# A change to a kernel

A Trainium2 kernel in raw Bass. Each change is traced through the code before it is run; then its result is given, and at the end why.

## The inputs

The reference program's inputs, by name, type and shape:

~~~text
L0_attn_hidden_states: float32 [4, 512, 512]
L0_attn_attention_mask: int32 [2, 1024]
L0_attn_ln_g: float32 [512]
L0_attn_ln_b: float32 [512]
L0_attn_Wq: float32 [512, 512]
L0_attn_bq: float32 [512]
L0_attn_Wqa: float32 [512, 512]
L0_attn_bqa: float32 [512]
L0_attn_Wk: float32 [512, 512]
L0_attn_bk: float32 [512]
L0_attn_Wka: float32 [512, 512]
L0_attn_bka: float32 [512]
L0_attn_Wv: float32 [512, 512]
L0_attn_bv: float32 [512]
L0_ffn_gate_w: int32 [2048, 512]
L0_ffn_gate_scale: float32 [2048]
L0_ffn_up_w: int32 [2048, 512]
L0_ffn_up_scale: float32 [2048]
L0_ffn_down_w: int32 [512, 2048]
L0_ffn_down_scale: float32 [512]
L1_attn_Wq: float32 [512, 2048]
L1_attn_Wk: float32 [512, 2048]
L1_attn_Wv: float32 [512, 2048]
L1_attn_Wz: float32 [512, 2048]
L1_attn_Wa: float32 [512, 16]
L1_attn_Wb: float32 [512, 16]
L1_attn_conv_q_w: float32 [2048, 4]
L1_attn_conv_k_w: float32 [2048, 4]
L1_attn_conv_v_w: float32 [2048, 4]
L1_attn_norm_w: float32 [2048]
L1_attn_Wout: float32 [2048, 512]
L1_ffn_Wg: float32 [8, 512, 512]
L1_ffn_Wu: float32 [8, 512, 512]
L1_ffn_Wd: float32 [8, 512, 512]
L1_ffn_Wr: float32 [512, 8]
L1_ffn_temperature: float32 [1]
~~~

## The kernel

This version passes the check below. Parts that the changes do not touch are left out, as marked.

~~~python
import math
from contextlib import ExitStack, contextmanager
import numpy as np
import concourse.bass as bass
from concourse import mybir
F32 = mybir.dt.float32
F32R = mybir.dt.float32r
I32 = mybir.dt.int32
ALU = mybir.AluOpType
ACT = mybir.ActivationFunctionType
AX = mybir.AxisListType
P = 128
BATCH, SEQ, HID = 4, 512, 512
TOK = BATCH * SEQ
KC = HID // P
NTT = TOK // P
TPB = SEQ // P
# ... lines 18 to 27 left out
def product(pe, out, left, right, first=True, last=True):
    n = len(left)
    for k in range(n):
# ... lines 31 to 33 left out
        done = pe.matmul(out, ll, rh, start=False, stop=last and k == n - 1)
# ... lines 35 to 44 left out
def wait_apart(eng, sem, value):
    eng.wait_ge(sem, value)
    if not isinstance(value, int):
        eng.nop(nofuse=True)
class Chain:
    def __init__(self, eng, sem, base=0, apart=False):
        self.eng, self.sem, self.n, self.base, self.apart = eng, sem, 0, base, apart
    def link(self, ins):
        ins.then_inc(self.sem, 1)
        self.n += 1
        (wait_apart if self.apart else type(self.eng).wait_ge)(self.eng, self.sem, self.base + self.n)
# ... lines 56 to 59 left out
class Norm(Part):
    def __init__(self, nc, ctx, name, mem, rows=None, banks=None, normalise=True, rms=None, store=None):
        sem = Sems(nc, name)
        self.mem, self.normalise, self.turn, self.rms, self.store = mem, normalise, banks is not None, rms, store
# ... lines 64 to 68 left out
        if rms:
# ... lines 70 to 72 left out
            self.s_root = sem("root")
            self.s_res = sem("res")
# ... lines 75 to 81 left out
        self.s_turn = sem("turn")
# ... lines 83 to 87 left out
    def load(self, sp, g):
        for t in range(TPB):
            sp.dma_start(self.res[t], self.saved[:, bass.ds((g * TPB + t) * HID, HID)]).then_inc(self.s_res, 16)
# ... lines 91 to 93 left out
    def sync(self, sp):
# ... lines 95 to 98 left out
        if self.store is not None:
# ... lines 100 to 104 left out
            sp.wait_ge(self.s_store, 16 * BATCH)
    def statistics(self, dve, g):
        if self.rms:
            wait_apart(dve, self.s_res, (g + 1) * (16 * TPB))
            for t in range(TPB):
                dve.scalar_tensor_tensor(self.row(g, t), self.row(g, t), self.ms[:, bass.ds(g * TPB + t, 1)],
                                         self.res[t], op0=ALU.mult, op1=ALU.add).then_inc(self.s_sum, 1)
# ... lines 112 to 118 left out
        dve.tensor_scalar(self.std[:, :], self.mv[:, :, 1], LN_EPS, None, ALU.add).then_inc(self.s_var, 1)
    def normalised(self, dve, g, t, out):
        return dve.tensor_scalar(out, self.row(g, t), self.mv[:, t, 0:1], self.rstd[:, t:t + 1],
                                 ALU.subtract, ALU.mult)
# ... lines 123 to 127 left out
    def vector(self, dve):
        dve.sem_inc(self.s_lo, TPB)
        if self.rms:
            dve.tensor_reduce(self.ms[:, :], self.ssum.rearrange("p (j h) -> p j h", h=HEADS), AX.X,
                              ALU.add).then_inc(self.s_ms, 1)
            dve.wait_ge(self.s_ms, 1)
            dve.tensor_scalar(self.ms[:, :], self.ms[:, :], 1.0 / (HEADS * HDIM), RMS_EPS,
                              ALU.mult, ALU.add).then_inc(self.s_ms, 1)
# ... lines 136 to 146 left out
        with dve.Fori(0, BATCH - 1) as g:
# ... lines 148 to 156 left out
        for t in range(TPB):
            remainder(BATCH - 1, t)
# ... lines 159 to 163 left out
    def root(self, pool, g):
        wait_apart(pool, self.s_var, g + 1)
        pool.tensor_tensor(self.rstd[:, :], self.std[:, :], self.mem["minus_half"][:, 0:TPB],
                           ALU.pow).then_inc(self.s_std, 1)
    def gpsimd(self, pool):
# ... lines 169 to 172 left out
        if self.normalise:
            with pool.Fori(0, BATCH) as g:
                self.root(pool, g)
    def scalar(self, act):
        if self.turn:
            with act.Fori(0, BATCH) as g:
# ... lines 179 to 184 left out
    def tensor(self, pe):
        if self.turn:
            with pe.Fori(0, BATCH) as g:
# ... lines 188 to 195 left out
def gated_units(nc, name, mem, w_gate, w_up, w_down, units, before, name_after, scales=None, expert_weight=None,
                store=None):
    x_tok, xT_hi, xT_lo = mem["x_tok"], mem["xT_hi"], mem["xT_lo"]
    quantised = scales is not None
    with phase(nc) as ctx:
        sem = Sems(nc, name)
        def sb(what, shape, dt=F32):
            return ctx.enter_context(nc.sbuf_tensor(f"{name}_{what}", shape, dt))
        def bank(what):
            return ctx.enter_context(nc.psum_tensor(f"{name}_{what}", [P, 512], F32))
# ... lines 206 to 220 left out
        G = [bank(f"G{r}") for r in range(2)]
        U = [bank(f"U{r}") for r in range(2)]
        D = [bank(f"D{r}") for r in range(TPB)]
# ... lines 224 to 232 left out
        s_hhi = sem("hhi")
        s_hlo = sem("hlo")
# ... lines 235 to 241 left out
        after = Norm(nc, ctx, name_after, mem, store=store)
        NB = 2
        CH = FPU * BATCH
        def rotated(eng, before, body):
            before()
            with eng.Fori(0, units // 2 - 1) as i:
                body(i, False)
            body(units // 2 - 1, True)
        def weight_split_hi(act, pair, u, p):
            for m in range(3):
                if quantised:
                    act.wait_ge(s_deq, u * 3 + (m + 1))
                elif m == 0:
                    act.wait_ge(s_raw[p], pair * 48 + 48)
                act.activation(w_hi[p][m][:, :], flat[p][m], ACT.Copy).then_inc(s_whi, 1)
        with nc.Block() as block:
            @block.sync
            def _(sp):
                if quantised:
                    for t, src in ((scale_gate, scales[0]), (scale_up, scales[1]), (scale_down, scales[2])):
                        sp.dma_start(t[:, :], src).then_inc(s_const, 16)
                def load(u, p):
                    for m, w in enumerate((w_gate, w_up, w_down)):
                        src = w[u, :, :] if isinstance(u, int) else w[bass.ds(u, 1), :, :].rearrange("a p n -> (a p) n")
                        sp.dma_start(raw[p][m][:, :], src).then_inc(s_raw[p], 16)
# ... lines 267 to 273 left out
                with sp.Fori(1, units // 2) as i:
# ... lines 275 to 279 left out
            def _(pe):
                for part in ahead:
                    part.tensor(pe)
                pe.sem_inc(s_ahead, 1)
                pe.sem_inc(s_d, 2 * TPB)
                def gate_up(u, t, p):
# ... lines 286 to 288 left out
                    for f in range(FPU):
# ... lines 290 to 292 left out
                        for m, (out, done) in enumerate(((G, s_g), (U, s_u))):
# ... lines 294 to 296 left out
                            product(pe, out[f][:, :], left, right).then_inc(done, 1)
                def down(u, t, p):
                    s = u * BATCH + t
                    pe.wait_ge(s_hlo, s * FPU + 2 + FPU)
                    for tt in range(TPB):
                        pe.wait_ge(s_acc, s * TPB + (tt + 1))
                        at = slice(tt * P, (tt + 1) * P)
                        left = [(in_hi[t % 2][:, f, at], in_lo[t % 2][:, f, at]) for f in range(FPU)]
# ... lines 305 to 307 left out
                def body(i, last):
                    steps = [(2 * i + p, t, p) for p in range(2) for t in range(BATCH)]
                    for n, step in enumerate(steps):
# ... lines 311 to 314 left out
                        down(*step)
                rotated(pe, lambda: gate_up(0, 0, 0), body)
            @block.scalar
            def _(act):
# ... lines 319 to 326 left out
                def step(u, t, p):
                    for f in range(FPU):
                        r = u * CH + (t * FPU + f)
                        act.wait_ge(s_g, r + 1)
                        wait_apart(act, s_h, r + 1)
                        if quantised:
                            sc = scale_gate[:, bass.ds(u * FPU + f, 1)]
                            act.activation(gated[f][:, :], G[f][:, :], ACT.Silu, scale=sc).then_inc(s_silu, 1)
                        else:
                            act.activation(gated[f][:, :], G[f][:, :], ACT.Silu).then_inc(s_silu, 1)
                        act.wait_ge(s_h, r + 3)
                        act.wait_ge(s_d, (u * BATCH + t) * TPB + TPB)
                        act.activation(in_hi[t % 2][:, f, :], inner[f][:, :], ACT.Copy).then_inc(s_hhi, 1)
                def body(i, last):
                    for p in range(2):
                        for t in range(BATCH):
                            step(2 * i + p, t, p)
                            if t == 1 and not (last and p):
                                act.wait_ge(s_d, (2 * i + p) * (BATCH * TPB) + 2 * TPB)
# ... lines 346 to 348 left out
            def _(pool):
                pool.sem_inc(s_hlo, 2)
# ... lines 351 to 358 left out
                def body(i, last):
                    for p in range(2):
                        for t in range(BATCH):
                            for f in range(FPU):
                                r = (2 * i + p) * CH + (t * FPU + f)
                                pool.wait_ge(s_hhi, r + 1)
                                pool.tensor_tensor(in_lo[t % 2][:, f, :], inner[f][:, :],
                                                   f32(in_hi[t % 2][:, f, :]), ALU.subtract).then_inc(s_hlo, 1)
                            if t == 1 and not (last and p):
                                weight_split_lo(2 * i + p + 1, 1 - p)
                            if last and p and t:
                                after.root(pool, t - 1)
                    if last:
                        after.root(pool, BATCH - 1)
                rotated(pool, lambda: None, body)
            @block.vector
            def _(dve):
                dve.sem_inc(s_h, NB)
                dve.sem_inc(s_acc, TPB)
                def dequantise(pair, p):
                    dve.wait_ge(s_raw[p], pair * 48 + 48)
# ... lines 380 to 382 left out
                    for f in range(FPU):
                        last = dve.scalar_tensor_tensor(flat[p][2][:, f * HID:(f + 1) * HID],
                                                        raw[p][2][:, f * HID:(f + 1) * HID], 128.0,
                                                        scale_down[:, :], op0=ALU.subtract, op1=ALU.mult)
                    last.then_inc(s_deq, 1)
                def inner_chunks(u, t, p):
                    for f in range(FPU):
# ... lines 390 to 392 left out
                        dve.wait_ge(s_hlo, r + 1)
                        if quantised:
                            ins = dve.scalar_tensor_tensor(inner[f][:, :], U[f][:, :],
                                                           scale_up[:, bass.ds(u * FPU + f, 1)], gated[f][:, :],
                                                           op0=ALU.mult, op1=ALU.mult)
                        else:
                            ins = dve.tensor_tensor(inner[f][:, :], U[f][:, :], gated[f][:, :], ALU.mult)
                        ins.then_inc(s_h, 1)
                def add(u, t, p, e):
                    for tt in range(TPB):
                        s = (u * BATCH + t) * TPB + tt
# ... lines 404 to 407 left out
                        if expert_weight is None:
                            ins = dve.tensor_tensor(row, D[tt][:, :], row, ALU.add)
                        else:
                            ins = dve.scalar_tensor_tensor(row, D[tt][:, :],
                                                           expert_weight[:, bass.ds(e + j * EXPERTS, 1)], row,
                                                           op0=ALU.mult, op1=ALU.add)
# ... lines 414 to 419 left out
                def rows_done(u, t):
                    dve.wait_ge(s_acc, (u * BATCH + t) * TPB + 2 * TPB)
                    after.rows_done(dve, t)
                def body(i, last):
                    steps = [(2 * i + p, t, p) for p in range(2) for t in range(BATCH)]
                    for n, (u, t, p) in enumerate(steps):
# ... lines 426 to 433 left out
                        add(u, t, p, i)
                    if last:
                        rows_done(u, BATCH - 1)
                rotated(dve, lambda: inner_chunks(0, 0, 0), body)
def until(eng, sem, value):
    if not isinstance(value, int) or value > 0:
        eng.wait_ge(sem, value)
def pooled_attention(nc, mem, x, w, biases):
    x_tok, ident = mem["x_tok"], mem["ident"]
    NAMES = ("q", "qa", "k", "ka", "v")
    SCALE = 1.0 / math.sqrt(HID)
    with phase(nc) as ctx:
        sem = Sems(nc, "pool")
        def sb(what, shape, dt=F32):
            return ctx.enter_context(nc.sbuf_tensor(f"pool_{what}", shape, dt))
        w_hi = {n: sb(f"w{n}_hi", [P, KC, HID], F32R) for n in NAMES}
        w_lo = {n: sb(f"w{n}_lo", [P, KC, HID], F32R) for n in NAMES}
        h_hi, h_lo = sb("h_hi", [P, KC, SEQ], F32R), sb("h_lo", [P, KC, SEQ], F32R)
        m_hi, m_lo = sb("m_hi", [P, KC, SEQ], F32R), sb("m_lo", [P, KC, SEQ], F32R)
        xn = sb("xn", [P, TPB, HID])
        hf = [sb(f"hf{j}", [P, SEQ]) for j in range(2)]
# ... lines 455 to 461 stand in the diff
        stats, mv = sb("stats", [P, TPB, 6]), sb("mv", [P, TPB, 2])
        var, rstd = sb("var", [P, TPB]), sb("rstd", [P, TPB])
        stats2, mv2 = sb("stats2", [P, TPB, 6]), sb("mv2", [P, TPB, 2])
        var2, rstd2 = sb("var2", [P, TPB]), sb("rstd2", [P, TPB])
        banks = [ctx.enter_context(nc.psum_tensor(f"pool_bank{j}", [P, SEQ], F32)) for j in range(4)]
        turned = [ctx.enter_context(nc.psum_tensor(f"pool_turned{j}", [P, TPB, P], F32)) for j in range(2)]
        back = [ctx.enter_context(nc.psum_tensor(f"pool_back{j}", [P, HID], F32)) for j in range(2)]
        G_, B_, BQ, BQA, BK, BKA, BV = (lambda k, n=n: col[:, n * KC + k:n * KC + k + 1] for n in range(7))
        staging = {"q": qf, "k": kf, "qa": mixed, "v": vf, "ka": res}
        ORDER = ("q", "k", "qa", "v", "ka")
# ... lines 472 to 478 left out
        s_ones = sem("ones")
        s_n1 = sem("n1")
        s_r1 = sem("r1")
        s_t = sem("t")
        s_hf = sem("hf")
        s_hhi, s_hlo = sem("hhi"), sem("hlo")
        s_mm = sem("mm")
# ... lines 486 to 511 stand in the diff
                view = x_tok[:, :].rearrange("p (j n) -> p j n", n=HID)
                def row(b):
                    sp.dma_start(view[:, b * TPB:(b + 1) * TPB, :],
                                 x[b, :, :].rearrange("(j p) n -> p j n", p=P)).then_inc(s_x, 16)
                    sp.wait_ge(s_x, (b + 1) * 16)
# ... lines 517 to 523 left out
                for b in range(1, BATCH):
                    row(b)
            @block.tensor
            def _(pe):
                def weights_ready(n):
                    at = ORDER.index(n)
                    pe.wait_ge(s_wlo_p if at % 2 else s_wlo_d, at // 2 + 1)
                def chunks(kind, b, rh, rl):
                    for m in range(KC):
                        at = place(kind, b, m)
                        until(pe, s_ev, at - 3)
                        product(pe, banks[m][:, :],
                                [(w_hi[kind][:, k, m * P:(m + 1) * P], w_lo[kind][:, k, m * P:(m + 1) * P])
                                 for k in range(KC)],
                                [(rh[:, k, :], rl[:, k, :]) for k in range(KC)]).then_inc(s_mm, 1)
                def turn(b):
                    pe.wait_ge(s_n1, b * N1 + N1)
                    for k in range(KC):
                        until(pe, s_hf, b * KC + (k - 1))
# ... lines 543 to 583 stand in the diff
                for n, c in ((0, 3), (1, 5)):
                    act.activation(scaled[:, n * KC:(n + 1) * KC], col[:, c * KC:(c + 1) * KC], ACT.Copy,
                                   scale=SCALE).then_inc(s_scaled, 1)
                act.wait_ge(s_scaled, 2)
                def split_hi(n):
                    act.wait_ge(s_raw[n], 16)
                    act.activation(w_hi[n][:, :, :], staging[n][:, :, :], ACT.Copy).then_inc(s_whi, 1)
                def bank(kind, b, m):
                    act.wait_ge(s_mm, place(kind, b, m) + 1)
                    return banks[m][:, :]
                def turn(b, first=False):
                    for k in range(KC):
                        act.wait_ge(s_t, b * KC + (k + 1))
                        until(act, s_hlo, b * KC + (k - 1))
                        act.activation(hf[k % 2][:, :], turned[k % 2][:, :, :].rearrange("p a b -> p (a b)"),
                                       ACT.Identity, bias=B_(k), scale=G_(k)).then_inc(s_hf, 1)
                        act.wait_ge(s_hf, b * KC + (k + 1))
# ... lines 601 to 652 stand in the diff
                def weight_lo(at):
                    n = ORDER[at]
                    pool.wait_ge(s_whi, at + 1)
                    pool.tensor_tensor(w_lo[n][:, :, :], staging[n][:, :, :], f32(w_hi[n][:, :, :]),
                                       ALU.subtract).then_inc(s_wlo_p, 1)
                def split_lo(hi_sem, lo_sem, hi, lo, src, b):
                    for m in range(KC):
                        pool.wait_ge(hi_sem, b * KC + (m + 1))
                        pool.tensor_tensor(lo[:, m, :], src(m), f32(hi[:, m, :]), ALU.subtract).then_inc(lo_sem, 1)
# ... lines 662 to 688 stand in the diff
                        x_tok[:, bass.ds(b * (TPB * HID) + t * HID, HID)]
                def weight_lo(at):
                    n = ORDER[at]
                    dve.wait_ge(s_whi, at + 1)
                    dve.tensor_tensor(w_lo[n][:, :, :], staging[n][:, :, :], f32(w_hi[n][:, :, :]),
                                      ALU.subtract).then_inc(s_wlo_d, 1)
                def first_norm(b, first=False):
                    wait_apart(dve, s_x, b * 16 + 16)
                    at = b * N1
                    for t in range(TPB):
                        dve.bn_stats(stats[:, t, :], row(b, t)).then_inc(s_n1, 1)
                    for t in range(TPB):
                        wait_apart(dve, s_n1, at + (t + 1))
                        dve.bn_aggr(mv[:, t, :], stats[:, t, :]).then_inc(s_n1, 1)
                    for t in range(TPB):
                        dve.wait_ge(s_n1, at + (TPB + t + 1))
                        dve.tensor_scalar(var[:, t:t + 1], mv[:, t, 1:2], LN_EPS, None, ALU.add).then_inc(s_n1, 1)
                    dve.wait_ge(s_r1, b + 1)
                    if not first:
                        dve.wait_ge(s_t, b * KC)
# ... lines 709 to 733 stand in the diff
                        dve.wait_ge(s_b, b * TPB + (t + 1))
                        dve.tensor_tensor(row(b, t), row(b, t), back[t % 2][:, :], ALU.add).then_inc(s_add, 1)
                        wait_apart(dve, s_add, b * TPB + (t + 3))
                        dve.bn_stats(stats2[:, t, :], row(b, t)).then_inc(s_n2, 1)
                    for t in range(TPB):
                        wait_apart(dve, s_n2, at + (t + 1))
                        dve.bn_aggr(mv2[:, t, :], stats2[:, t, :]).then_inc(s_n2, 1)
                    for t in range(TPB):
                        dve.wait_ge(s_n2, at + (TPB + t + 1))
                        dve.tensor_scalar(var2[:, t:t + 1], mv2[:, t, 1:2], LN_EPS, None, ALU.add).then_inc(s_n2, 1)
                    dve.wait_ge(s_r2, b + 1)
                    for t in range(TPB):
                        dve.tensor_scalar(row(b, t), row(b, t), mv2[:, t, 0:1], rstd2[:, t:t + 1],
                                          ALU.subtract, ALU.mult).then_inc(s_n2, 1)
                def prologue():
                    dve.memset(ones[:, :], 1.0).then_inc(s_ones, 1)
                    dve.wait_ge(s_ones, 1)
# ... lines 751 to 766 stand in the diff
        self.mem, self.w, self.n, self.n_tok = mem, w, n, n_tok
        self.by_token, self.by_feature = by_token, by_feature
        (self.w_hi, self.w_lo), (self.w_f, self.rows) = parts, plain
        self.prod, self.turned = banks
        self.s_w, self.s_hi, self.s_lo = sem("w"), sem("hi"), sem("lo")
        self.s_p = sem("p")
# ... lines 773 to 775 left out
        self.s_out = sem("out")
# ... lines 777 to 784 left out
    def sync(self, sp):
        if self.by_feature is not None:
            with sp.Fori(0, BATCH) as b:
                wait_apart(sp, self.s_r, b + 1)
                sp.dma_start(self.by_feature[:, bass.ds(b * SEQ, SEQ)], self.rows[0:self.n, :]).then_inc(self.s_out, 16)
            sp.wait_ge(self.s_out, 16 * BATCH)
    def vector(self, dve):
        n = self.n_tok
        with dve.Fori(0, BATCH) as b:
# ... lines 794 to 796 left out
        dve.wait_ge(self.s_c, BATCH)
        if self.by_feature is not None:
            dve.wait_ge(self.s_out, 16 * BATCH)
    def scalar(self, act):
        for b in range(BATCH):
            act.wait_ge(self.s_p, b + 1)
            if b:
                act.wait_ge(self.s_t, b)
                if self.by_feature is not None:
                    act.wait_ge(self.s_out, 16 * b)
            act.activation(self.rows, self.prod, ACT.Copy).then_inc(self.s_r, 1)
    def tensor(self, pe):
        xT_hi, xT_lo = self.mem["xT_hi"], self.mem["xT_lo"]
        pe.wait_ge(self.s_lo, 1)
        for b in range(BATCH):
# ... lines 812 to 823 left out
        pe.wait_ge(self.s_c, BATCH)
def lagged_attention(nc, mem, w_heads, w_out, conv, norm_w, tables, band, lag_a, lag_b, saved, before):
# ... lines 826 to 828 left out
    STEPS = HEADS * BATCH
    CONV = LAGS
    SPLIT_AT = {1: (0, 1), 2: (2, 3), 3: (4,)}
    with phase(nc) as ctx:
        sem = Sems(nc, "lag")
        def sb(what, shape, dt=F32):
            return ctx.enter_context(nc.sbuf_tensor(f"lag_{what}", shape, dt))
        def bank(what, shape=(P, SEQ)):
            return ctx.enter_context(nc.psum_tensor(f"lag_{what}", list(shape), F32))
# ... lines 838 to 860 left out
        ones = sb("ones", [P, 1])
        ssum = mem["ssum"]
        A, B = bank("A"), bank("B")
        scores = bank("scores", (P, TPB, 256))
        NORM_AT = 160
        VT, O = bank("VT"), bank("O")
        OP = [bank(f"OP{j}") for j in range(2)]
# ... lines 868 to 884 left out
        s_n2 = sem("n2")
        s_rn = sem("rn")
        s_b = sem("b")
        s_gate = sem("gate")
        s_p1 = sem("p1")
        s_p2 = sem("p2")
# ... lines 891 to 896 left out
        def slots(eng, task):
            def slot(i, c):
                steps = []
                for lag in range(4):
                    ok = not isinstance(i, int) or 0 <= 8 * i + c - lag < STEPS
                    steps.append(Step(i, c - lag) if ok else None)
                task(*steps)
            for c in range(3):
                slot(0, c)
            with eng.Fori(0, STEPS // 8 - 1) as i:
                for c in range(3, 11):
                    slot(i, c)
            for c in range(3, 11):
                slot(STEPS // 8 - 1, c)
        class Step:
            def __init__(self, i, c):
                if not isinstance(i, int):
                    self.s, self.head = i * 8 + c, i * 2 + c // BATCH
                else:
                    self.s, self.head = 8 * i + c, 2 * i + c // BATCH
                self.b, self.buf, self.wbuf = c % BATCH, c % 2, (c // BATCH) % 2
                self.known = isinstance(i, int)
            def past(self, eng, sem_, per=1, back=1):
                until(eng, sem_, (self.s - (back - 1)) * per)
            def past_apart(self, eng, sem_):
                self.past(eng, sem_)
                if not self.known:
                    eng.nop(nofuse=True)
            def now(self, eng, sem_, per=1, part=None):
                eng.wait_ge(sem_, self.s * per + (per if part is None else part))
        def next_head(st):
            return not st.known or st.head + 1 < HEADS
        def at(t, col):
            return t[:, bass.ds(col, 1)]
        with nc.Block() as block:
            @block.sync
            def _(sp):
                def load(head):
                    one = slice(head, head + 1) if isinstance(head, int) else bass.ds(head, 1)
# ... lines 936 to 941 left out
                for t, src in ((cos_sin[:, :, :].rearrange("p a n -> p (a n)"), tables), (band_t[:, :], band),
                               (conv_t[:, :], conv), (norm_t[:, :], norm_w)):
                    sp.dma_start(t, src).then_inc(s_const, 16)
# ... lines 945 to 947 left out
                def task(f, l1, l2, l3):
                    if f:
# ... lines 950 to 954 left out
                        src = lag_b[slice(row, row + 1) if isinstance(row, int) else bass.ds(row, 1),
                                    f.b * SEQ:(f.b + 1) * SEQ]
                        sp.dma_start(b_row[:, 0:SEQ], src.to_broadcast([P, SEQ])).then_inc(s_b, 16)
# ... lines 958 to 967 left out
            def _(pe):
                def projection(st, n, out, done):
                    cols = slice(st.b * SEQ, (st.b + 1) * SEQ)
                    product(pe, out[:, :],
                            [(w_hi[st.wbuf][:, n, k, :], w_lo[st.wbuf][:, n, k, :]) for k in range(KC)],
                            [(xT_hi[:, k, cols], xT_lo[:, k, cols]) for k in range(KC)]).then_inc(done, 1)
# ... lines 974 to 979 left out
                def task(f, l1, l2, l3):
# ... lines 981 to 988 left out
                    if l2:
                        l2.now(pe, s_p2)
# ... lines 991 to 1021 left out
                    if l1:
                        l1.now(pe, s_sqr, 2)
                        l1.past(pe, s_p1)
                        for n in range(2):
                            for t in range(TPB):
                                col = NORM_AT + n * TPB + t
                                pe.matmul(scores[:, 0, col:col + 1], squares[:, n, t * P:(t + 1) * P], ones[:, :],
# ... lines 1029 to 1047 left out
            def _(act):
                def split_hi(head, buf, mats):
                    act.wait_ge(s_raw, head * 32 + 32)
                    for n in mats:
                        if n < 4:
                            act.activation(w_hi[buf][:, n, :, :], raw[:, n, :, :], ACT.Copy).then_inc(s_whi, 1)
                        else:
                            act.activation(wo_hi[buf][:, :], raw_out[:, :], ACT.Copy).then_inc(s_whi, 1)
# ... lines 1056 to 1058 left out
                split_hi(0, 0, range(5))
# ... lines 1060 to 1062 left out
                def task(f, l1, l2, l3):
                    if f:
                        for n, (done, src, out) in enumerate(((s_q, A, s_sq), (s_k, B, s_sk))):
                            f.now(act, done)
                            f.past(act, s_cqk, 8, 2)
                            act.activation(act_in[n][f.buf][:, PAD:], src[:, :], ACT.Silu).then_inc(out, 1)
# ... lines 1069 to 1080 left out
                    if l1:
                        l1.now(act, s_b, 16)
                        l1.past_apart(act, s_p1)
                        for t in range(TPB):
                            tok = l1.b * TPB + t
                            last = act.activation(gate[:, t, :], b_row[:, t * P:t * P + BAND], ACT.Tanh,
                                                  scale=at(lag_a, l1.head + tok * HEADS))
                        last.then_inc(s_gate, 1)
                    if l2:
                        l2.now(act, s_otok)
                        l2.past_apart(act, s_ylo)
                        for t in range(TPB):
                            tok = l2.b * TPB + t
                            last = act.activation(y[:, t * P:(t + 1) * P], o_tok[:, t, :], ACT.Square,
                                                  accum_out=at(ssum, l2.head + tok * HEADS))
# ... lines 1096 to 1125 left out
            def _(pool):
                def split_lo(head, buf, mats):
                    for n in mats:
                        pool.wait_ge(s_whi, head * 5 + (n + 1))
                        if n < 4:
                            pool.tensor_tensor(w_lo[buf][:, n, :, :], raw[:, n, :, :], f32(w_hi[buf][:, n, :, :]),
                                               ALU.subtract).then_inc(s_wlo, 1)
                        else:
                            pool.tensor_tensor(wo_lo[buf][:, :], raw_out[:, :], f32(wo_hi[buf][:, :]),
                                               ALU.subtract).then_inc(s_wlo, 1)
# ... lines 1136 to 1139 left out
                def task(f, l1, l2, l3):
                    if f:
                        f.past(pool, s_s, 1, 2)
                        for n, (c, out) in enumerate(((cq, rot_q[f.buf][:, 0:SEQ]), (ck, rot_k[f.buf][:, :]))):
                            f.now(pool, s_cqk, 8, 7 + n)
                            pool.tensor_tensor(out, c[:, :], cos_sin[:, 0, :], ALU.mult).then_inc(s_cos, 1)
# ... lines 1146 to 1148 left out
                    if l1:
# ... lines 1150 to 1153 left out
                        pool.tensor_tensor(prob[:, :, :], prob[:, :, :],
                                           band_t[:, :].unsqueeze(1).to_broadcast([P, TPB, BAND]),
                                           ALU.mult).then_inc(s_p2, 1)
# ... lines 1157 to 1163 left out
            def _(dve):
                for part in ahead:
                    part.vector(dve)
                dve.sem_inc(s_acc, 2)
# ... lines 1168 to 1173 left out
                dve.memset(ones[:, :], 1.0).then_inc(s_init, 1)
                dve.tensor_scalar(lag_a, lag_a, 0.5, None, ALU.mult).then_inc(s_init, 1)
# ... lines 1176 to 1182 left out
                def task(f, l1, l2, l3):
# ... lines 1184 to 1202 left out
                    if l2:
                        l2.now(dve, s_ot)
                        l2.now(dve, s_sz)
                        dve.scalar_tensor_tensor(y[:, :], O[:, :], at(norm_t, l2.head), y[:, :],
                                                 op0=ALU.mult, op1=ALU.mult).then_inc(s_y, 1)
                    if l3:
                        for t in range(TPB):
# ... lines 1210 to 1212 left out
                            dve.tensor_tensor(row, OP[t % 2][:, :], row, ALU.add).then_inc(s_acc, 1)
                    if f:
                        for n, (rot, sw) in enumerate(((rot_q[f.buf][:, 0:SEQ], swapped[0]),
                                                       (rot_k[f.buf][:, :], swapped[1]))):
                            f.now(dve, s_swap[n], 32)
                            dve.tensor_tensor(sw[:, :], sw[:, :], cos_sin[:, 1, :], ALU.mult).then_inc(s_rot, 1)
                        for n, (rot, sw) in enumerate(((rot_q[f.buf][:, 0:SEQ], swapped[0]),
# ... lines 1220 to 1222 left out
                            dve.tensor_tensor(rot, rot, sw[:, :], ALU.add).then_inc(s_rot, 1)
                    if l1:
                        l1.now(dve, s_s)
                        l1.past(dve, s_rn)
                        dve.tensor_scalar(norm2[:, :], scores[:, 0, NORM_AT:NORM_AT + 2 * TPB], 1e-24, None,
                                          ALU.max).then_inc(s_n2, 1)
                        l1.now(dve, s_gate)
                        l1.past(dve, s_o)
                        dve.scalar_tensor_tensor(prob[:, :, :], gate[:, :, :], 1.0, scores[:, :, 0:BAND],
                                                 op0=ALU.add, op1=ALU.mult).then_inc(s_p1, 1)
# ... lines 1233 to 1235 left out
class Route(Part):
    CENTER, LOWER, UPPER = 1.0 / math.e, 0.5 - math.log(4.0 / 3.0), 0.5
    def __init__(self, nc, ctx, logits, temperature, number):
        sem = Sems(nc, "route")
# ... lines 1240 to 1244 left out
        self.key, self.picked, self.both, self.left = (tile(n) for n in ("key", "picked", "both", "left"))
        self.best, self.total, self.none, self.some = (small(n, [P, NTT]) for n in ("best", "total", "none", "some"))
        self.num, self.temp, self.inv_t = small("num", [P, EXPERTS]), small("temp", [P, 1]), small("inv_t", [P, 1])
        self.s_in, self.s_own, self.s_t = sem("in"), sem("own"), sem("t")
# ... lines 1249 to 1251 left out
    def early(self, sp):
        sp.dma_start(self.num, self.number).then_inc(self.s_in, 16)
        sp.dma_start(self.temp, self.temperature.rearrange("(a n) -> a n", a=1).to_broadcast([P, 1])).then_inc(self.s_in, 16)
# ... lines 1255 to 1262 left out
    def vector(self, dve):
        inh, dist, zone, wz, fb, out = self.inh, self.dist, self.zone, self.wz, self.fb, self.out
        key, picked, both, left = self.key, self.picked, self.both, self.left
# ... lines 1266 to 1269 left out
        dve.reciprocal(self.inv_t, self.temp).then_inc(self.s_t, 1)
        step = Chain(dve, self.s_own).link
# ... lines 1272 to 1274 left out
        step(dve.scalar_tensor_tensor(zone, inh, UPPER, zone, op0=ALU.is_le, op1=ALU.mult))
# ... lines 1276 to 1306 left out
def program(nc, a, out):
    lag_b = nc.dram_tensor("lag_b_scratch", [2 * HEADS, TOK], F32, kind="Internal").ap()
# ... lines 1309 to 1347 left out
def kernel(**inputs):
# ... lines 1349 to 1404 left out
    result = run_bass_kernel_spmd(nc, [host], core_ids=[0])
    return result.results[0]["out"].reshape(BATCH, SEQ, HID)
~~~

## The check

Each version is built for the chip and then run in the instruction-level simulator with its race detector on. The run must end, and the outputs must be finite and agree with the reference within bounds. A version can fail by a data race, a semaphore race, a deadlock, NaN or inf, wrong values, a read of memory that it has not written, or a refusal by the build. The simulator fills memory that was never written with NaN and refuses most reads of bytes that still belong to an earlier tile. The race detector takes semaphore waits and drains, with what follows from them, as order. Queue order serves between TensorE's matmuls and transposes, except in the row-tile case below; on another engine it does not order a compute instruction's write after an earlier compute instruction's read, whatever the distance. It also counts as data races, when nothing orders them, two engines on one PSUM bank and 32-partition quadrant, reads included; two matmuls from different row tiles of one tiling mode into one bank and quadrant; and two Pool instructions in which different Q7 cores both read or both write the same 16 partitions, the cores being counted from each operand's start partition. A wait on an engine's compute instruction covers its earlier compute instructions. Most reads of SBUF or PSUM bytes last written under another tensor's name are refused, padding included.

## Change 1, to the kernel above

~~~diff
--- before.py
+++ after.py
@@ -455,7 +455,6 @@
         qf, kf, vf = sb("qf", [P, KC, SEQ]), sb("kf", [P, KC, SEQ]), sb("vf", [P, KC, SEQ])
         mixed, res = sb("mixed", [P, KC, SEQ]), sb("res", [P, KC, SEQ])
         expw = [sb(f"expw{j}", [P, SEQ]) for j in range(KC)]
-        cum = sb("cum", [P, SEQ])
         ones = sb("ones", [P, 1])
         col = sb("col", [P, 7 * KC])
         scaled = sb("scaled", [P, 2 * KC])
@@ -486,26 +485,34 @@
         s_ev = sem("ev")
         s_qhi, s_qlo = sem("qhi"), sem("qlo")
         s_mhi, s_mlo = sem("mhi"), sem("mlo")
-        s_p1 = sem("p1")
-        s_p2 = sem("p2")
+        s_step = {k: sem(f"step_{k}") for k in ("qa", "ka")}
+        s_gain = {k: sem(f"gain_{k}") for k in ("qa", "ka")}
+        s_out = {k: sem(f"out_{k}") for k in ("qa", "ka")}
         s_b = sem("b")
         s_add = sem("add")
         s_n2 = sem("n2")
         s_r2 = sem("r2")
         N1 = 4 * TPB
         N2 = 4 * TPB
-        ROW = 6 * KC
+        ROW = 4 * KC
         FRONT, SLOT = 3 * KC, 5 * KC
         def place(kind, b, m):
-            if kind in ("v", "ka"):
-                return FRONT + b * SLOT + ("v", "ka").index(kind) * KC + m
-            n = ("q", "k", "qa").index(kind) * KC + m
-            return n if isinstance(b, int) and b == 0 else FRONT + (b - 1) * SLOT + 2 * KC + n
+            if isinstance(b, int) and b == 0 and kind in ("q", "k", "qa"):
+                return ("q", "k", "qa").index(kind) * KC + m
+            if isinstance(b, int) and b == BATCH - 1 and kind == "ka":
+                return FRONT + b * SLOT + KC + m
+            own = b if kind in ("v", "ka") else b - 1
+            return FRONT + own * SLOT + ("v", "q", "ka", "k", "qa").index(kind) * KC + m
+        def step(b, m, n):
+            return b * ROW + (m // 2 * 8 + n * 2 + m % 2)
         def in_slots(eng, prologue, slot):
             prologue()
-            with eng.Fori(0, BATCH - 1) as i:
+            slot(0, 1)
+            with eng.Fori(1, BATCH - 1) as i:
                 slot(i, i + 1)
             slot(BATCH - 1, None)
+        def later(b):
+            return not isinstance(b, int) or b > 0
         with nc.Block() as block:
             @block.sync
             def _(sp):
@@ -543,41 +550,44 @@
                         for t in range(TPB):
                             last = pe.transpose(turned[k % 2][:, t, :], xn[:, t, k * P:(k + 1) * P], ident[:, :])
                         last.then_inc(s_t, 1)
-                def queries_and_keys(b, first=False):
-                    if first:
-                        weights_ready("q")
+                def queries(b):
                     pe.wait_ge(s_hlo, b * KC + KC)
                     chunks("q", b, h_hi, h_lo)
-                    if first:
-                        weights_ready("k")
-                    chunks("k", b, h_hi, h_lo)
                 def query_weights(b):
                     pe.wait_ge(s_qlo, b * KC + KC)
                     chunks("qa", b, m_hi, m_lo)
                 def prologue():
                     turn(0)
-                    queries_and_keys(0, True)
+                    weights_ready("q")
+                    queries(0)
+                    weights_ready("k")
+                    chunks("k", 0, h_hi, h_lo)
                     weights_ready("qa")
                     query_weights(0)
                     weights_ready("v")
                     weights_ready("ka")
-                def slot(b, nxt):
-                    chunks("v", b, h_hi, h_lo)
-                    pe.wait_ge(s_mlo, b * KC + KC)
-                    chunks("ka", b, m_hi, m_lo)
-                    if nxt is not None:
-                        turn(nxt)
-                        queries_and_keys(nxt)
-                    pe.wait_ge(s_p2, b * ROW + (ROW + 1))
+                def turn_back(b):
+                    pe.wait_ge(s_out["ka"], b * KC + KC)
                     for t in range(TPB):
                         pe.wait_ge(s_add, b * TPB + (t + 1))
                         for m in range(KC):
                             last = pe.transpose(back[t % 2][:, m * P:(m + 1) * P], res[:, m, t * P:(t + 1) * P],
                                                 ident[:, :])
                         last.then_inc(s_b, 1)
+                def slot(b, nxt):
+                    chunks("v", b, h_hi, h_lo)
                     if nxt is not None:
+                        turn(nxt)
+                        queries(nxt)
+                    if later(b):
+                        turn_back(b - 1)
+                    pe.wait_ge(s_mlo, b * KC + KC)
+                    chunks("ka", b, m_hi, m_lo)
+                    if nxt is not None:
+                        chunks("k", nxt, h_hi, h_lo)
                         query_weights(nxt)
                 in_slots(pe, prologue, slot)
+                turn_back(BATCH - 1)
             @block.scalar
             def _(act):
                 act.wait_ge(s_col, 16)
@@ -601,52 +611,59 @@
                         if not first:
                             act.wait_ge(s_mm, place("v", b - 1, KC - 1) + 1)
                         act.activation(h_hi[:, k, :], hf[k % 2][:, :], ACT.Copy).then_inc(s_hhi, 1)
-                def queries_and_keys(b, first=False):
+                def queries(b):
                     for m in range(KC):
                         src = bank("q", b, m)
-                        if not first:
-                            act.wait_ge(s_p1, b * ROW)
+                        until(act, s_gain["qa"], b * KC)
                         act.activation(qf[:, m, :], src, ACT.Identity, bias=BQ(m)).then_inc(s_ev, 1)
+                def split_queries(b):
+                    for m in range(KC):
                         act.wait_ge(s_ev, place("q", b, m) + 1)
-                        if not first:
+                        if later(b):
                             act.wait_ge(s_mm, place("ka", b - 1, KC - 1) + 1)
                         act.activation(m_hi[:, m, :], qf[:, m, :], ACT.Copy).then_inc(s_qhi, 1)
-                    if first:
-                        split_hi("qa")
-                        split_hi("v")
+                def keys(b):
                     for m in range(KC):
-                        act.activation(kf[:, m, :], bank("k", b, m), ACT.Identity, bias=BK(m)).then_inc(s_ev, 1)
-                def exponentials(kind, b, column, free_sem, free_value):
+                        src = bank("k", b, m)
+                        until(act, s_out["qa"], b * KC)
+                        act.activation(kf[:, m, :], src, ACT.Identity, bias=BK(m)).then_inc(s_ev, 1)
+                def exponentials(kind, b, column, other, rows_of_other):
                     for m in range(KC):
                         src = bank(kind, b, m)
-                        if free_sem is not None:
-                            act.wait_ge(free_sem, free_value)
+                        if later(rows_of_other):
+                            act.wait_ge(s_out[other], (rows_of_other - 1) * KC + (m + 1))
                         act.activation(expw[m][:, :], src, ACT.Exp, bias=scaled[:, column + m:column + m + 1],
                                        scale=SCALE).then_inc(s_ev, 1)
                 def split_mixed(b):
                     for m in range(KC):
-                        act.wait_ge(s_p1, b * ROW + (m + 1) * 6)
+                        act.wait_ge(s_out["qa"], b * KC + (m + 1))
                         act.wait_ge(s_mm, place("qa", b, KC - 1) + 1)
                         act.activation(m_hi[:, m, :], mixed[:, m, :], ACT.Copy).then_inc(s_mhi, 1)
                 def prologue():
                     split_hi("q")
                     split_hi("k")
                     turn(0, True)
-                    queries_and_keys(0, True)
-                    exponentials("qa", 0, 0, None, 0)
+                    queries(0)
+                    split_queries(0)
+                    split_hi("qa")
+                    keys(0)
+                    split_hi("v")
                     split_hi("ka")
-                    split_mixed(0)
+                    exponentials("qa", 0, 0, "ka", 0)
                 def slot(b, nxt):
                     for m in range(KC):
                         src = bank("v", b, m)
-                        act.wait_ge(s_p2, b * ROW + 1)
+                        until(act, s_out["ka"], b * KC)
                         act.activation(vf[:, m, :], src, ACT.Identity, bias=BV(m)).then_inc(s_ev, 1)
-                    exponentials("ka", b, KC, s_p1, b * ROW + ROW)
                     if nxt is not None:
                         turn(nxt)
-                        queries_and_keys(nxt)
-                        exponentials("qa", nxt, 0, s_p2, b * ROW + (ROW + 1))
-                        split_mixed(nxt)
+                        queries(nxt)
+                    split_mixed(b)
+                    exponentials("ka", b, KC, "qa", b + 1)
+                    if nxt is not None:
+                        split_queries(nxt)
+                        keys(nxt)
+                        exponentials("qa", nxt, 0, "ka", nxt)
                 in_slots(act, prologue, slot)
             @block.gpsimd
             def _(pool):
@@ -662,27 +679,46 @@
                 def root(b, steps, n, src, out, done):
                     pool.wait_ge(steps, b * n + 3 * TPB)
                     pool.tensor_tensor(out[:, :], src[:, :], mem["minus_half"][:, 0:TPB], ALU.pow).then_inc(done, 1)
-                def front_lo(b):
+                def split_h(b):
                     split_lo(s_hhi, s_hlo, h_hi, h_lo, lambda m: hf[m % 2][:, :], b)
-                    split_lo(s_qhi, s_qlo, m_hi, m_lo, lambda m: qf[:, m, :], b)
+                def gain(kind, b, pair, by):
+                    for m in (2 * pair, 2 * pair + 1):
+                        pool.wait_ge(s_step[kind], step(b, m, 0) + 1)
+                        pool.tensor_tensor(expw[m][:, :], expw[m][:, :], by[:, m, :],
+                                           ALU.mult).then_inc(s_gain[kind], 1)
+                def result(kind, b, pair, by, out):
+                    for m in (2 * pair, 2 * pair + 1):
+                        pool.wait_ge(s_step[kind], step(b, m, 3) + 1)
+                        pool.tensor_tensor(out[:, m, :], expw[m][:, :], by[:, m, :], ALU.mult).then_inc(s_out[kind], 1)
                 def prologue():
                     root(0, s_n1, N1, var, rstd, s_r1)
-                    split_lo(s_hhi, s_hlo, h_hi, h_lo, lambda m: hf[m % 2][:, :], 0)
+                    split_h(0)
                     weight_lo(1)
                     split_lo(s_qhi, s_qlo, m_hi, m_lo, lambda m: qf[:, m, :], 0)
                     weight_lo(3)
-                    split_lo(s_mhi, s_mlo, m_hi, m_lo, lambda m: mixed[:, m, :], 0)
                 def slot(b, nxt):
                     if nxt is not None:
                         root(nxt, s_n1, N1, var, rstd, s_r1)
-                        front_lo(nxt)
-                    root(b, s_n2, N2, var2, rstd2, s_r2)
+                    gain("qa", b, 0, qf)
                     if nxt is not None:
-                        split_lo(s_mhi, s_mlo, m_hi, m_lo, lambda m: mixed[:, m, :], nxt)
+                        split_h(nxt)
+                    result("qa", b, 0, kf, mixed)
+                    gain("qa", b, 1, qf)
+                    result("qa", b, 1, kf, mixed)
+                    split_lo(s_mhi, s_mlo, m_hi, m_lo, lambda m: mixed[:, m, :], b)
+                    if later(b):
+                        root(b - 1, s_n2, N2, var2, rstd2, s_r2)
+                    gain("ka", b, 0, mixed)
+                    if nxt is not None:
+                        split_lo(s_qhi, s_qlo, m_hi, m_lo, lambda m: qf[:, m, :], nxt)
+                    until(pool, s_b, b * TPB)
+                    result("ka", b, 0, vf, res)
+                    gain("ka", b, 1, mixed)
+                    result("ka", b, 1, vf, res)
                 in_slots(pool, prologue, slot)
+                root(BATCH - 1, s_n2, N2, var2, rstd2, s_r2)
             @block.vector
             def _(dve):
-                dve.sem_inc(s_p2, 1)
                 dve.sem_inc(s_add, 2)
                 def row(b, t):
                     return x_tok[:, (b * TPB + t) * HID:(b * TPB + t + 1) * HID] if isinstance(b, int) else \
@@ -709,25 +745,26 @@
                     for t in range(TPB):
                         dve.tensor_scalar(xn[:, t, :], row(b, t), mv[:, t, 0:1], rstd[:, t:t + 1],
                                           ALU.subtract, ALU.mult).then_inc(s_n1, 1)
-                def pooling(kind, b, m, sem_, at, gain, by, out):
-                    chain = Chain(dve, sem_, at)
-                    dve.wait_ge(s_ev, place(kind, b, m) + 1)
-                    e = expw[m]
-                    chain.link(dve.tensor_tensor_scan(cum[:, :], ones[:, :].to_broadcast([P, SEQ]), e[:, :], 0.0, ALU.mult, ALU.add))
-                    chain.link(dve.reciprocal(cum[:, :], cum[:, :]))
-                    chain.link(dve.tensor_tensor(e[:, :], e[:, :], cum[:, :], ALU.mult))
-                    chain.link(dve.tensor_tensor(e[:, :], e[:, :], gain, ALU.mult))
-                    chain.link(dve.tensor_tensor_scan(cum[:, :], ones[:, :].to_broadcast([P, SEQ]), e[:, :], 0.0, ALU.mult, ALU.add))
-                    chain.link(dve.tensor_tensor(out, cum[:, :], by, ALU.mult))
-                def first_pooling(b, first=False):
-                    if not first:
-                        dve.wait_ge(s_mlo, b * KC)
-                    for m in range(KC):
-                        pooling("qa", b, m, s_p1, b * ROW + 6 * m, qf[:, m, :], kf[:, m, :], mixed[:, m, :])
-                def second_pooling(b):
-                    dve.wait_ge(s_add, b * TPB + 2)
-                    for m in range(KC):
-                        pooling("ka", b, m, s_p2, b * ROW + (6 * m + 1), mixed[:, m, :], vf[:, m, :], res[:, m, :])
+                def pooling(kind, b, out):
+                    every = ones[:, :].to_broadcast([P, SEQ])
+                    done = s_step[kind]
+                    def own(m, n):
+                        dve.wait_ge(done, step(b, m, n) + 1)
+                    for pair in range(KC // 2):
+                        both = [(m, expw[m][:, :], out[:, m, :]) for m in (2 * pair, 2 * pair + 1)]
+                        for m, e, c in both:
+                            dve.wait_ge(s_ev, place(kind, b, m) + 1)
+                            dve.tensor_tensor_scan(c, every, e, 0.0, ALU.mult, ALU.add).then_inc(done, 1)
+                        for m, e, c in both:
+                            own(m, 0)
+                            dve.reciprocal(c, c).then_inc(done, 1)
+                        for m, e, c in both:
+                            own(m, 1)
+                            dve.wait_ge(s_gain[kind], b * KC + (m + 1))
+                            dve.tensor_tensor(c, e, c, ALU.mult).then_inc(done, 1)
+                        for m, e, c in both:
+                            own(m, 2)
+                            dve.tensor_tensor_scan(e, every, c, 0.0, ALU.mult, ALU.add).then_inc(done, 1)
                 def second_norm(b):
                     at = b * N2
                     for t in range(TPB):
@@ -751,16 +788,16 @@
                     weight_lo(0)
                     first_norm(0, True)
                     weight_lo(2)
-                    first_pooling(0, True)
                     weight_lo(4)
                 def slot(b, nxt):
                     if nxt is not None:
                         first_norm(nxt)
-                    second_pooling(b)
-                    second_norm(b)
-                    if nxt is not None:
-                        first_pooling(nxt)
+                    pooling("qa", b, mixed)
+                    if later(b):
+                        second_norm(b - 1)
+                    pooling("ka", b, res)
                 in_slots(dve, prologue, slot)
+                second_norm(BATCH - 1)
 class Projection(Part):
     def __init__(self, nc, ctx, name, mem, w, n, by_token, n_tok, parts, plain, banks, by_feature=None):
         sem = Sems(nc, name)
~~~

### Trace

1. The hunks in order.
 - Buffers: `cum` [P, SEQ] is removed.
 - Semaphores: `s_p1`, `s_p2` go; `s_step`, `s_gain`, `s_out` arrive, each for "qa" and "ka". `ROW` becomes 16; `place` is renumbered; `step` and `later` are new; `in_slots` peels slot 0.
 - PE: new order v, turn, q, turn_back of the previous batch, ka, k, qa; one `turn_back` after the loop.
 - ACT: `queries`, `split_queries`, `keys` are separated; waits on `qf`, `kf`, `vf`, `expw` change; `split_mixed` moves into its own batch's slot.
 - Pool: `gain` and `result` multiplications are new; the splits and roots move.
 - DVE: `pooling` runs chunks in pairs, with `mixed`/`res` as scratch; `second_norm` lags by one batch.

2. Numbering. With KC=4, FRONT=12, SLOT=20, batch 0 has q 0..3, k 4..7, qa 8..11. Slot 0 has v(0) 12..15, q(1) 16..19, ka(0) 20..23, k(1) 24..27, qa(1) 28..31; slot 1 starts at 32. Slot 3 has v 72..75 and ka(3), by its special case, 12+60+4 = 76..79. PE issues exactly this order, and ACT evicts v, q, ka exponentials, k, qa exponentials. Is bank m reused too early? `until(pe, s_ev, at - 3)` for v(0), m=0 asks 9, which is the eviction of place 8, same bank. ka(3), m=0 asks 73, the eviction of v(3), place 72. The numbering agrees at both ends.

3. `step(b, m, n)`: DVE issues, per pair, n outer and m inner. Pair 0 gives 0..7, pair 1 gives 8..15; m=3, n=3 gives 8+6+1 = 15, so 16 per batch equals `ROW`. `s_gain` and `s_out` count 4 per batch with m rising 0,1,2,3. Each has one incrementing engine, so no wait can be met by a foreign increment.

4. `expw[m]`. ACT writes the exponential; DVE scan waits `s_ev`; Pool `gain` waits step n=0 and rewrites it in place; DVE's product waits `s_gain` at `b * KC + (m + 1)`; DVE's second scan writes it after `own(m, 2)`, so its own earlier read has completed; Pool `result` waits n=3. Can ACT overwrite early? ka(b) calls with rows b+1 and waits `s_out["qa"]` at b*4+m+1; qa(nxt) waits `s_out["ka"]` at b*4+m+1. At batch 0 `later(0)` skips a wait that has no earlier user to protect.

5. `mixed` is now DVE scratch, and the old `dve.wait_ge(s_mlo, b * KC)` is gone. Does the first scan of qa(b) run over batch b-1's readers? DVE's ka(b-1) products waited for all four `s_gain["ka"]`. In Pool order those gains follow `split_lo(s_mhi, s_mlo, ...)` and the qa results, and that split waited for ACT's `s_mhi`. ACT's copy, Pool's split and Pool's gains are all behind DVE's own earlier wait. For batch 0 `mixed` holds staged qa weights, read by ACT and by DVE's `weight_lo(2)`. DVE's queue order would not cover that read, but the chain does: PE's `weights_ready("qa")` waits `s_wlo_d` 2, then s_mm, ACT's s_ev 9, and DVE's scan. This closes.

6. `res` lost `dve.wait_ge(s_add, b * TPB + 2)`. Readers are PE's transposes in `turn_back(b-1)`. DVE runs `second_norm(b - 1)` directly before `pooling("ka", b, res)` and waits `s_b` to (b-1)*4+4, so all of them are finished. Pool's result also has `until(pool, s_b, b * TPB)`. Batch 0 staged weights: `weight_lo(4)` makes `s_wlo_d` 3, which PE's `weights_ready("ka")` needs before any ka product, and DVE's scan needs that product's exponential. Covered.

7. `qf`: Pool gain of batch b reads it; `queries(nxt)` waits `s_gain["qa"]` at nxt*4. ACT's own read in `split_queries(b)` is behind Pool's split on `s_qhi`, earlier in Pool order than those gains. `kf`: read only by qa results; `keys` waits `s_out["qa"]` nxt*4. `vf`: read by ka results; eviction waits `s_out["ka"]` b*4. At batch 0 the three hold weights, and the first overwrite follows a product whose `weights_ready` waited for their low split.

8. `m_hi`/`m_lo` carry q splits and mixed splits. `split_mixed(b)` waits s_mm for the last qa(b); `split_queries(nxt)` waits the last ka(b), via `place("ka", b - 1, KC - 1) + 1`. PE had waited s_qlo or s_mlo, so Pool's reads of m_hi are finished too. Pool's low writes follow `s_qhi`/`s_mhi`. `h_hi`: k(nxt) is now read late in slot b; `turn(nxt+1)` still waits for v(nxt), which PE issues after k(nxt). That holds too.

9. Can the engines block in slot b? DVE `first_norm(nxt)` and Pool `root(nxt)` meet first. DVE's qa scan releases Pool's first gains; PE's turn needs only s_n1 and ACT; Pool's `split_h(nxt)` feeds PE q(nxt). DVE pair 0 waits only on gains already issued; Pool's result 0, gain 1, result 1 follow. ACT's `queries(nxt)` needs gain 1, which does not depend on ACT. Then `split_mixed`, Pool's split, PE.

10. PE stands in `turn_back(b-1)`, needing `s_out["ka"]` 4b (previous slot) and `s_add`: starting at 2, t=2 needs DVE's add of t=0, and DVE is in `second_norm(b-1)`. DVE needs `s_r2`; Pool's `root(b - 1)` stands after its mixed split, which needs only ACT. PE then runs ka; ACT exponentials; DVE ka scan; Pool gain 0; ACT `split_queries`; Pool's q split; Pool's results. ACT's later qa exponentials wait for results that no longer need ACT. No cycle.

11. Prologue and end. ACT splits in order q, k, qa, v, ka, matching `ORDER`. `weight_lo(2)` needs s_whi 3, after `split_queries(0)`; `weight_lo(3)` needs 4, after `keys(0)`, whose weights Pool already split. In slot 3 there is no nxt; exp ka(3) waits up to `s_out["qa"]` 16, the full total. The tail `turn_back(3)`, `second_norm(3)` and `root(3)` pair up.

12. Legality and values. The operands of Pool's new multiplications are `expw`, `qf`, `kf`, `vf`, `mixed`, `res`, all SBUF, from partition 0, so no PSUM reaches Pool through them and its cores keep their own partitions. The Trainium skill's VectorE page says queue order does not make a DVE read-after-write safe; `own` waits before every dependent step. Algebra: exp·gain·(1/cum), scanned, times by, the old product with factors in another order; only rounding changes. PSUM is still 4+2+2 banks; SBUF shrinks.

13. Weighing: the riskiest access is DVE's scan into `mixed`, closed by the preceding `s_gain["ka"]` waits and Pool's order behind them. Every printed dependence traced has an ordering wait, and the slot sequence drains. The forecast is a pass, with left-out lines as the remaining doubt.

Verdict before the run: it passes the check (chance of passing: 88 in 100).

### Result

The version passed the check.

## Why change 1 passed

A near version deadlocked:

~~~text
DeadlockException: Deadlock detected!
simulate(): machine quiescent with 23 timeline(s) still parked — deadlock:
  core 0 I-1291: parked on SemWait { wait: SyncWait { sync_type: semaphore, id: 115, ant_name: Some("pool_t"), wait_mode: sem_ge_reg, wait_value: None, wait_reg: Some("Activation_tmp_1287") }, receive_overhead_ns: 4 }
  core 0 I-1587: parked on SemWait { wait: SyncWait { sync_type: semaphore, id: 117, ant_name: Some("pool_hhi"), wait_mode: sem_ge_reg, wait_value: None, wait_reg: Some("Pool_tmp_1584") }, receive_overhead_ns: 35 }
[cut]
~~~

From that version to this one:

~~~diff
--- before.py
+++ after.py
@@ -577,9 +577,9 @@
                 def slot(b, nxt):
                     chunks("v", b, h_hi, h_lo)
-                    if later(b):
-                        turn_back(b - 1)
                     if nxt is not None:
                         turn(nxt)
                         queries(nxt)
+                    if later(b):
+                        turn_back(b - 1)
                     pe.wait_ge(s_mlo, b * KC + KC)
                     chunks("ka", b, m_hi, m_lo)
~~~

The easiest place to break was the order of PE's slot. `turn(nxt)` and `queries(nxt)` stand before `turn_back(b - 1)`.

In the near version `turn_back(b - 1)` came first. By the code, at b=1 its t=2 waits for `s_add` 3. The count is 2 until DVE's `second_norm(0)` adds row 0. DVE reaches that only after `pooling("qa", b, mixed)`, whose product for m=2 needs `s_gain["qa"]` 7. Pool has given 6, because `gain("qa", b, 1, qf)` stands behind `split_h(nxt)`. That split waits for `s_hhi` 9, which comes from ACT's `turn(nxt)`. ACT waits for `s_t` 9, which comes from PE's `turn(nxt)`, queued behind `turn_back`. The cycle is closed.

The message fits: I-1291 (Activation) is parked on `pool_t`, and I-1587 (Pool) on `pool_hhi`. Both use register wait values, as inside the loop. The PE and DVE waits are in the cut part, so those two links are likely, from the code.

In the passing order PE's turn needs only `s_n1` and ACT's `s_hf`. ACT then feeds Pool, Pool releases gain pair 1, and DVE reaches `second_norm`. What decides is queue order: a wait holds back the work queued behind it on that engine.

On a chip. No chip run of this version is shown, and a pass in the simulator leaves that open.

The trace in hindsight. The forecast was right. Steps 9 and 10 decided it: they follow the slot with PE's turn ahead of `turn_back`.

Step 9 is false in "gain 1, which does not depend on ACT". Pool's gain pair 1 stands after `split_h(nxt)`, which waits on `s_hhi` from ACT's `turn(nxt)`. It is harmless here because ACT issues that turn before `queries(nxt)`, but it is the link that closes the near version's cycle.

Step 13 names the scan into `mixed` as riskiest; the near run shows the PE order to be at least as delicate. The other counts tested agree with the code: places 72 to 79, `s_out` 16, `s_wlo_d` 2, `s_ev` 9. The result settles the doubt about left-out lines for this check.

To carry over. When work is delayed by one loop trip across several in-order queues, check for each engine that nothing the delayed work still depends on is queued behind a wait on that work. Follow every wait through the instructions queued in front of its producer.
